# A change to a kernel

A Trainium2 kernel in raw Bass. Each change is traced through the code before it is run; then its result is given, and at the end why.

## The inputs

The reference program's inputs, by name, type and shape:

~~~text
x: float32 [32, 128, 1024]
ctx_4096: float32 [32, 128, 1024]
L0_xattn_Wq: float32 [128, 128]
L0_xattn_bq: float32 [128]
L0_xattn_Wk: float32 [128, 128]
L0_xattn_bk: float32 [128]
L0_xattn_Wv: float32 [128, 128]
L0_xattn_bv: float32 [128]
L0_xattn_Wo: float32 [128, 128]
L0_xattn_bo: float32 [128]
L0_xattn_gn_w: float32 [128]
L0_xattn_gn_b: float32 [128]
L1_xattn_Wq: float32 [1024, 1024]
L1_xattn_Aq: float32 [1024, 16]
L1_xattn_Bq: float32 [16, 1024]
L1_xattn_Wk: float32 [1024, 256]
L1_xattn_Ak: float32 [1024, 16]
L1_xattn_Bk: float32 [16, 256]
L1_xattn_Wv: float32 [1024, 256]
L1_xattn_Av: float32 [1024, 16]
L1_xattn_Bv: float32 [16, 256]
L1_xattn_Wo: float32 [1024, 1024]
L1_xattn_Ao: float32 [1024, 16]
L1_xattn_Bo: float32 [16, 1024]
~~~

## The kernel

This version passes the check below. Parts that the changes do not touch are left out, as marked.

~~~python
from contextlib import ExitStack
import concourse.bass as bass
from concourse import mybir
F32 = mybir.dt.float32
F32R = mybir.dt.float32r
BF16 = mybir.dt.bfloat16
ALU = mybir.AluOpType
ACT = mybir.ActivationFunctionType
AX_X = mybir.AxisListType.X
P = 128
BANK = 512
DMA = 16
def xattn_two_layers(nc, x, ctx_4096, ctx_turned, first_layer, wkv_in, w_units, factors_kv, factors_q, factors_o, out):
    B, E, L = x.shape
# ... lines 15 to 27 left out
    GB = 4
    NG = B // GB
    PAIRS = B // 2
    PRODUCTS = 7
# ... lines 32 to 37 left out
    with ExitStack() as ctx:
# ... lines 39 to 132 left out
        c_sb = sb("c_sb", [P, 4, BANK])
# ... lines 134 to 167 left out
        wo = [[tile_at(f"wo{m}_{part}", place[m], F32R) for part, place in enumerate((hi_place, lo_place))]
              for m in range(PRODUCTS)]
# ... lines 170 to 172 left out
        probT += [sb(f"probT{i}", [P, BANK]) for i in range(EARLY_PROBS, EARLY_PROBS + 2)]
        assert at[0] == hT_place + 2 * PIECE
        at[0] = q_place
        s2_sb = sb("s2_sb", [P, BANK])
        h_blk = [sb(f"h_blk{i}", [P, BANK]) for i in range(2)]
        lse_rows = sb("lse_rows", [P, 1, 2, P])
        at[0] = q_place + 4 * 2 * GB * 2 * P
        probT += [sb(f"probT{i}", [P, BANK]) for i in range(EARLY_PROBS + 2, PROBS)]
        h_blk += [sb(f"h_blk{i}", [P, BANK]) for i in (2, 3)]
        banks = [ctx.enter_context(nc.psum_tensor(f"bank{i}", [P, 2 * BANK], F32)) for i in range(4)]
        def bank(i):
            return banks[i // 2][:, i % 2 * BANK:(i % 2 + 1) * BANK]
        def f32(ap):
            return ap.bitcast(F32)
        wqT0, wkT0, woT0 = (w0T[:, i * P:(i + 1) * P] for i in range(3))
        S = {n: ctx.enter_context(nc.semaphore(n)) for n in (
            "const", "y_in0", "y_in1", "yT_in0", "yT_in1", "x_in0", "x_in1", "w_raw0", "w_raw1", "w_raw2", "first_in", "lora_in_kv", "lora_in_q", "lora_in_o",
            *(f"wkv_in{i}" for i in range(4)), "lora_a_hi", "lora_b_hi", "lora_a_dve", "lora_a_lo", "lora_b_lo",
            "bq_scaled", "score_bias",
            "prep_mm", "prep_merged", "prep_hi", "wkv_lo_pool", "wkv_lo_dve", "prep_lo",
            "wo_out0", "wo_out1", "wo_out2",
            "yT_hi", "yT_lo", "ysum", "gram_mm", "gram_m", "gram_h", "gram_turn", "gram", "t1_mm", "t1", "sbq",
            "s_mm", "s_sb", "s_max", "s_neg", "s_exp", "s_rec", "att", "n1_mm", "n1", "mix_mm",
            "mix", "mix_hi", "mix_lo", "att_bv", "xbias_mm", "xbias", "x_hi", "x_lo", "mx_mm", "bn", "agg", "st", "st_hi", "st_lo", "st_sum",
            "st1_mm", "dev", "nm", "st2", "st2_mm", "ve", "pow", "gsc", "gbi", "h", "kv_mm",
            "kv", "kv_keys", "kT_mm", "kT_hi", "kT", "h_out0", "h_out1", "kv_out0", "kv_out1", "stack_ones",
# ... lines 199 to 205 stand in the diff
            "ident_zero", "mask_zero", "ident", "above", "mask", "half", "avg", "stats"))}
        units = [("kv", c, 0) for c in range(NC)]
        units += [("q", c, half) for c in range(NC) for half in range(2)]
        units += [("o", *of) for c in range(GROUP) for of in ((c, 0), (c, 1), (c + GROUP, 1), (c + GROUP, 0))]
        N_UNITS = len(units)
        FIRST_Q, FIRST_O = NC, NC + 2 * NC
        def unit_of(b):
            return FIRST_Q + b - 1
        LOWER = (3, 5, 7)
        POOL_LOWER = tuple(n for n in range(NC) if n not in LOWER)
        FACTOR_ROWS, A_LOWER, B_LOWER = slice(0, 3 * HD), slice(HD, 2 * HD), slice(2 * HD, 3 * HD)
        MODULES = {"kv": 1, "q": 2, "o": 3}
        LATE_STATS = B - 3
        def raw_of(n):
            return (n - FIRST_Q) % RAW
        def raw_in(n):
            return DMA * ((n - FIRST_Q) // RAW + 1)
        def raw_piece(n):
            return wkv_raw[:, units[n][1], :] if n < FIRST_Q else w_raw[raw_of(n)][:]
        def prep_parts(n):
            m, c, half = units[n]
            raw = raw_piece(n)
            if m == "kv":
                return raw, wkv_hi[:, c, :], wkv_lo[:, c, :]
            hi, lo = (wq[:, half * GROUP:(half + 1) * GROUP, part, c, :].rearrange(
                "p j (g d) -> p g j d", g=GQ) for part in range(2))
# ... lines 232 to 273 left out
        def step_of(w):
            return divmod(w - QUERY_SLOTS, STEP)
# ... lines 276 to 291 left out
        for w in range(QUERY_SLOTS + STEP, END):
            i = len(half_slot)
            pair, of = step_of(w)
# ... lines 295 to 311 left out
        def again_slot(n):
            w = QUERY_SLOTS - AHEAD + n
            pair, i = step_of(w)
# ... lines 315 to 362 left out
        READS = PRODUCTS
        LAST_PRODUCT = (PAIRS - 1, PRODUCTS - 1)
# ... lines 365 to 389 left out
        for i in range(EARLY_HALVES, HALVES):
            query_load_at.setdefault(half_slot[i] - 11, []).append(i)
            query_sum_at.setdefault(half_slot[i] - 4, []).append(i)
        def stack_free(k):
            return half_slot[full_used[1 + k % 2] // GQ - 1] + 1
        for n in range(0, HALVES * GQ, 2):
            if n >= 2 * GQ:
                w = again_slot(n + 1 - 2 * GQ) + 1
            else:
                w = max(stack_free(n // GQ), again_slot(n) - (8 if n >= GQ else 22))
            again_load_at.setdefault(w, []).append(n)
        soonest = 0
        for k in range(HALVES):
            chunk = [k // (GB * NQ) in groups for groups in LOG_GROUPS].index(True)
            soonest = max(soonest, log_slot[chunk] + LOG_OUT + 1, again_slot(GQ * (k - 1) - 1) + 1 if k >= 2 else max(stack_free(k), again_slot(GQ * k) - 21))
            again_rows_at.setdefault(soonest, []).append(k)
        def score_column(k):
            return k % (GB * GB * NQ)
        def log_columns(chunk):
            first = LOG_GROUPS[chunk][0] % GB * GB * NQ
            return slice(first, first + GB * NQ * len(LOG_GROUPS[chunk]))
        def hT_tile(i):
            b, half = divmod(i, 2)
            return [hT[(b // GB + 1) % 2][:, b % GB // 2, part, GROUP * half:GROUP * (half + 1), b % 2 * P:(b % 2 + 1) * P]
                    for part in range(2)]
        def turned(i):
# ... lines 416 to 421 stand in the diff
            return slice(0, NC) if half is None else slice(4 * half, 4 * half + 4)
        def tensor_program(pe):
            def small_bank(*key):
                if key in small_freed:
                    name, count = small_freed[key]
                    pe.wait_ge(S[name], count)
                return small[key]
            def wait_yT(b, half):
                pe.wait_ge(S["yT_lo"], 2 * b + half + 1)
            def prep_product(n):
                m, c, half = units[n]
                ps = small_bank("prep", n)
                if n < 4:
                    pe.wait_ge(S["lora_a_dve"], 1)
                else:
                    pe.wait_ge(S["lora_a_lo"], MODULES[m])
                pe.wait_ge(S["lora_b_lo"], MODULES[m])
                pe.matmul(ps, lora[m][FACTOR_ROWS, c * P:(c + 1) * P],
                          lora[m][FACTOR_ROWS, HID + half * BANK:HID + (half + 1) * BANK],
                          start=True, stop=True).then_inc(S["prep_mm"], 1)
            def gram_products(b):
                if b:
                    pe.wait_ge(S["gram_m"], b)
                    pe.wait_ge(S["gram_h"], b)
                for c in range(NC):
                    if c % 4 == 0:
# ... lines 448 to 470 left out
            def stats_product(b):
                ps = small_bank("st", b)
                pe.wait_ge(S["const"], CONST["stats"])
                pe.wait_ge(S["st_lo"], b + 1)
                pe.matmul(ps[:, 0:4], ones_avg[:], st_split[:].rearrange("p a n -> p (a n)"), start=True,
                          stop=True).then_inc(S["st1_mm"], 1)
            def var_product(b):
                ps = small_bank("var", b)
                pe.wait_ge(S["st2"], b + 1)
                pe.matmul(ps[:, 0:1], f32(ones_avg[:]), st2, start=True, stop=True).then_inc(S["st2_mm"], 1)
            def t1_product(b):
                ps = small_bank("t1", b)
                pe.wait_ge(S["first_in"], DMA)
                pe.wait_ge(S["gram"], b + 1)
                pe.matmul(ps[:, 0:P], gram[:], wkT0, start=True, stop=True).then_inc(S["t1_mm"], 1)
            def score_product(b):
                ps = small_bank("s", b)
                pe.wait_ge(S["t1"], b + 1)
                pe.matmul(ps[:, 0:P], wqT0, t1[:], start=True, stop=False)
                pe.wait_ge(S["sbq"], b + 1)
                pe.matmul(ps[:, 0:P], s_bq[:], wkT0, start=False, stop=True).then_inc(S["s_mm"], 1)
            def n1_product(b):
                ps = small_bank("n1", b)
                pe.wait_ge(S["att"], b + 1)
                pe.matmul(ps[:, 0:P], att[:], woT0, start=True, stop=True).then_inc(S["n1_mm"], 1)
            def mix_product(b):
                ps = small_bank("mix", b)
                pe.wait_ge(S["n1"], b + 1)
                pe.matmul(ps[:, 0:P], wv0[:], n1[:], start=True, stop=True).then_inc(S["mix_mm"], 1)
            def bias_product(b):
                ps = small_bank("xbias", b)
                pe.wait_ge(S["att_bv"], b + 1)
                pe.matmul(ps[:, 0:2], woT0, att_bv[:], start=True, stop=True).then_inc(S["xbias_mm"], 1)
# ... lines 504 to 509 stand in the diff
            def mixed_x(b):
                if b == 0:
                    pe.wait_ge(S["prep_merged"], NC)
                if b >= 2:
                    pe.wait_ge(S["h"], b - 1)
                if b == B - 1:
                    pe.wait_ge(S["hT_lo"], 3)
                pe.wait_ge(S["mix_hi"], b + 1)
                for part, xs in ((0, x_hi), (0, x_lo), (1, x_hi)):
                    if part:
                        pe.wait_ge(S["mix_lo"], b + 1)
                    elif xs is x_hi:
                        pe.wait_ge(S["x_hi"], b + 1)
                    else:
                        pe.wait_ge(S["x_lo"], b + 1)
                    for half in range(2):
                        of = slice(half * BANK, (half + 1) * BANK)
                        m = pe.matmul(mixed_banks(b)[:, of], mix_split[:, part, :], xs[:, of],
                                      start=part == 0 and xs is x_hi, stop=part == 1)
                m.then_inc(S["mx_mm"], 1)
            def turn_h(i):
                b, half = divmod(i, 2)
                if turn_freed[i]:
                    pe.wait_ge(S["hT_lo"], turn_freed[i])
                elif turn_bank(i) == 3:
                    pe.wait_ge(S["gram_m"], B)
                    pe.wait_ge(S["gram_h"], B)
# ... lines 537 to 550 left out
                    pe.wait_ge(S["h"], B - 1)
                if quarter < 2:
                    pe.wait_ge(S["hT_lo"], 4 * both + 3 + quarter)
                u = quarter // 2
                for c in range(quarter % 2 * GROUP, quarter % 2 * GROUP + GROUP):
                    for part, of in ((0, 0), (1, 0), (0, 1)):
                        m = pe.matmul(bank(u)[:, 2 * both * P:2 * (both + 1) * P], wq[:, u, part, c, :], hT[1][:, both, of, c, :],
                                      start=c == 0 and part == 0 and of == 0, stop=c == NC - 1 and of == 1)
                if both and quarter % 2:
                    m.then_inc(S["q_mm"], 1)
            def project_q(w):
                u, quarter = divmod(w, 4)
                group, block = divmod(u, NC)
                if quarter == 0:
                    pe.wait_ge(S["hT_lo"], 8 * (group + 1))
                    if u - 2 < 4 * EARLY_BLOCKS:
                        pe.wait_ge(S["q_full"], u - 1)
                    else:
                        pe.wait_ge(S["q_late_lo"], u - 1 - 4 * EARLY_BLOCKS)
                for c in (2 * quarter, 2 * quarter + 1):
                    for part, of in ((0, 0), (1, 0), (0, 1)):
                        m = pe.matmul(bank(u % 2).rearrange("p (a n) -> p a n", a=2), wq[:, block, part, c, :],
                                      hT[(group + 1) % 2][:, :, of, c, :],
                                      start=c == 0 and part == 0 and of == 0, stop=c == NC - 1 and of == 1)
                if quarter == 3:
                    m.then_inc(S["q_mm"], 1)
# ... lines 577 to 583 stand in the diff
                        pe.wait_ge(S["o"], done + 6)
                    elif m >= 2:
                        pe.wait_ge(S["o"], done + m - 1)
                    elif pair:
                        pe.wait_ge(S["o"], done - 1 + m)
                    else:
                        pe.wait_ge(S["q_late_lo"], NC * NG - 1 + m - 4 * EARLY_BLOCKS)
                place, fresh = out_bank(pair, m), m in FRESH
                if (pair, m) == LAST_PRODUCT:
                    chunks, columns = range(GROUP), slice(part * 2 * P, (part + 1) * 2 * P)
                    if part == 1:
                        pe.wait_ge(S["o"], done + 7)
                        place, fresh = out_bank(pair, m - 1), True
                else:
                    chunks, columns = (2 * part, 2 * part + 1), slice(0, 4 * P)
                for c in chunks:
                    for of, w in ((0, 0), (0, 1), (1, 0)):
                        mm = pe.matmul(place[:, columns], op_of(pair, m)[:, of, c, :], wo[m][w][:, c, columns],
                                       start=fresh and c == 0 and of == 0 and w == 0,
                                       stop=c == GROUP - 1 and of == 1, skip_group_check=not fresh)
                if part == 0 and (pair, m) == LAST_PRODUCT:
                    mm.then_inc(S["o_mm"], 1)
                if part == 1:
                    mm.then_inc(S["o_mm"], 1)
            def scores_of_half(i):
                block, b = divmod(i, GB)
# ... lines 610 to 650 left out
            def scores_again(n):
# ... lines 652 to 656 left out
                else:
                    pe.wait_ge(S["st_exp"], n - 1)
# ... lines 659 to 662 left out
                pe.matmul(again_bank(n), k_stack[STACK_ROWS, 2 + k % 2, g, :],
                          again_stack(k)[STACK_ROWS, g, :, :].rearrange("p j n -> p (j n)"),
                          start=True, stop=True).then_inc(S["st_mm"], 1)
            def context(k, w):
# ... lines 667 to 676 left out
                pe.wait_ge(S["st_exp"], GQ * (k + 1))
# ... lines 678 to 680 left out
                m.then_inc(S["pv_mm"], 1)
            def keep_on(n):
                for _ in range(n):
                    pe.transpose(bank(3)[:, 3 * P:4 * P], ident[:], ident[:])
            pe.wait_ge(S["const"], CONST["ident"])
            keep_on(34)
            for n in range(4):
                prep_product(n)
            gram_products(0)
            prep_product(4)
            prep_product(5)
            turn_gram(0)
            prep_product(6)
            t1_product(0)
            kv_products(0, (0,))
            prep_product(7)
            kv_products(0, (1,))
            score_product(0)
            kv_products(0, (2, 4, 3))
            kv_products(0, (6, 5))
            n1_product(0)
            kv_products(0, (7,))
            mix_product(0)
            for b in range(1, B):
                last = b == B - 1
                gram_products(b)
                if b > 1:
                    prep_product(unit_of(b - 1))
# ... lines 709 to 716 stand in the diff
                kv_products(b, (3,))
                if last:
# ... lines 719 to 732 stand in the diff
                    var_product(b - 1)
                kv_products(b, (7,))
                if last:
                    turn_h(3)
            mixed_x(B - 1)
            turn_k(B - 1)
            for w in range(END):
                if w in half_at:
                    scores_of_half(half_at[w])
                if w < 4:
                    turn_h(turn_at[w])
                if w < 8:
                    project_first(w)
                elif w < QUERY_SLOTS:
                    project_q(w)
                else:
                    pair, i = step_of(w)
                    if i in PRODUCT_SLOTS:
                        project_o(pair, *PRODUCT_SLOTS[i])
                if w >= 4 and w in turn_at:
                    turn_h(turn_at[w])
                if w == 1:
                    stats_product(B - 1)
                if w == 2:
                    var_product(B - 1)
                if w in (3, 5):
# ... lines 759 to 766 left out
        def scalar_program(act):
# ... lines 768 to 802 left out
            def begin_gram(b):
                if b:
                    act.wait_ge(S["gram_turn"], b)
                    act.wait_ge(S["gram_h"], b)
# ... lines 807 to 867 left out
                if n == GB * GB * NQ * GQ:
                    act.wait_ge(S["lse"], 1)
                act.wait_ge(S["neg"], n + 1)
                for j in range(GROUP):
                    part = score_bank(n)[:, j * P:(j + 1) * P]
                    act.activation(part, part, ACT.Exp, bias=negs[:, n % NEGS, j:j + 1], scale=SCORE1,
                                   accum_out=sums[:, score_column(k), g, j:j + 1]).then_inc(S["exp"], 1)
            def logarithms(chunk):
                part = sums[:, log_columns(chunk), :, :].rearrange("p h g j -> p (h g j)")
                act.wait_ge(S["exp"], GQ * GROUP * GB * NQ * (LOG_GROUPS[chunk][-1] + 1))
                act.activation(part, part, ACT.Ln).then_inc(S["ln"], 1)
            def probabilities(n):
                k, g = divmod(n, GQ)
                if n == 0:
                    act.wait_ge(S["prep_mm"], N_UNITS)
                    act.wait_ge(S["h"], B)
                if prob_place[n] == EARLY_PROBS and not prob_freed[n]:
                    act.wait_ge(S["q_mm"], NC * NG)
                if prob_place[n] == EARLY_PROBS + 2 and not prob_freed[n]:
                    act.wait_ge(S["q_out1"], 3 * DMA * NC * NG // 4)
                if prob_freed[n]:
                    act.wait_ge(S["pv_mm"], prob_freed[n])
                act.wait_ge(S["st_mm"], n + 1)
                act.activation(probT[prob_place[n]][:], again_bank(n), ACT.Exp, scale=SCORE1).then_inc(S["st_exp"], 1)
            def evacuate_context(k):
                if k == 0:
# ... lines 894 to 900 stand in the diff
            round_factor("kv", False, 0)
            for half in range(2):
                round_yT(0, half)
            round_factor("kv", False, 1)
            prep_round(0)
            begin_gram(0)
            prep_round(1)
            sum_y(0)
            prep_round(2)
            scale_bias(0)
            for n in range(3, NC):
                prep_round(n)
            round_factor("q", False)
            softmax0(0)
            round_yT(1, 0)
            round_yT(1, 1)
            evacuate_n1(0)
            round_factor("q", True)
            evacuate_kv(0)
            split_x(0)
            for b in range(1, B):
                last = b == B - 1
                begin_gram(b)
                if b == 1:
                    sum_y(1)
                    round_mix(0)
# ... lines 927 to 935 left out
                if last:
# ... lines 937 to 942 left out
                if last:
# ... lines 944 to 947 left out
                if last:
# ... lines 949 to 968 left out
        def vector_program(dve):
            def lower_part(m, rows, of):
                return dve.tensor_tensor(lora[m][rows, of], lora_raw[m][rows, of], f32(lora[m][rows, of]), ALU.subtract)
# ... lines 972 to 974 left out
            def lower_b(m):
                dve.wait_ge(S["lora_b_hi"], MODULES[m])
                lower_part(m, B_LOWER, slice(HID, HID + COLS[m])).then_inc(S["lora_b_lo"], 1)
            def rest_yT(b, half):
# ... lines 979 to 982 left out
                dve.tensor_tensor(yT[b % 2][:, of, 1, :], yT_in[b % 2][:, of, :], f32(yT[b % 2][:, of, 0, :]),
                                  ALU.subtract).then_inc(S["yT_lo"], 1)
# ... lines 985 to 993 left out
            def begin_gram(b):
# ... lines 995 to 997 left out
                dve.tensor_tensor(gram[:], bank(3)[:, 0:P], gram_mixed[:], ALU.add).then_inc(S["gram_h"], 1)
            def finish_gram(b):
                dve.wait_ge(S["gram_h"], b + 1)
# ... lines 1001 to 1007 left out
            def weigh_bias(b):
                dve.wait_ge(S["att"], b + 1)
                dve.scalar_tensor_tensor(att_bias[:], att[:], 1.0, bias_rows[:, 2, :], ALU.mult, ALU.mult,
                                         accum_out=att_bv[:, b % 2:b % 2 + 1]).then_inc(S["att_bv"], 1)
# ... lines 1012 to 1026 left out
            def split_stats(b):
# ... lines 1028 to 1033 left out
                dve.tensor_tensor(st_split[:, 1, :], both_st, f32(st_split[:, 0, :]), ALU.subtract).then_inc(S["st_lo"], 1)
# ... lines 1035 to 1040 left out
            def deviation(b):
                mean = stat_sums[:, 0:1]
                dve.wait_ge(S["st_sum"], b + 1)
                dve.tensor_tensor(dev, st, mean, ALU.subtract).then_inc(S["dev"], 1)
                dve.tensor_tensor(nm[b % 2], xbias[b % 2], mean, ALU.subtract).then_inc(S["nm"], 1)
# ... lines 1046 to 1084 left out
            def rest_mix(b):
                dve.wait_ge(S["mix_hi"], b + 1)
                dve.tensor_tensor(mix_split[:, 1, :], mix[:], f32(mix_split[:, 0, :]), ALU.subtract).then_inc(S["mix_lo"], 1)
            def split_hT(i):
# ... lines 1089 to 1098 left out
                dve.tensor_tensor(lo, turned(i), f32(hi), ALU.subtract).then_inc(S["hT_lo"], 1)
            def rest_kT(b):
                dve.wait_ge(S["kT_hi"], b + 1)
                dve.tensor_tensor(kT_sb[b % 2][:, :, 1, :], small["kT", b][:, 0:KV].rearrange("p (q t) -> p q t", q=NQ),
                                  f32(kT_sb[b % 2][:, :, 0, :]), ALU.subtract).then_inc(S["kT"], 1)
            def keep_q(u):
# ... lines 1105 to 1111 left out
                if u == 2 * GROUP:
                    for last in range(N_UNITS - RAW, N_UNITS):
                        dve.wait_ge(S[f"wo_out{raw_of(last)}"], raw_out(last))
# ... lines 1115 to 1119 left out
            def split_q(u):
                pair, of = divmod(u, 2)
                hi, lo = (q_part[pair % 2][:, part, :, of, :] for part in range(2))
                made = bank(u % 2).rearrange("p (b n) -> p b n", b=GB)
# ... lines 1124 to 1126 left out
                dve.tensor_scalar(hi, made, 1.0, None, ALU.mult).then_inc(S["q_late_hi"], 1)
                dve.wait_ge(S["q_late_hi"], u + 1 - 4 * EARLY_BLOCKS)
                dve.tensor_tensor(lo, made, f32(hi), ALU.subtract).then_inc(S["q_late_lo"], 1)
# ... lines 1130 to 1140 left out
                    dve.wait_ge(S["exp"], GQ * (n - NEGS + 1))
                dve.wait_ge(S["max"], n + 1)
                dve.tensor_scalar(negs[:, n % NEGS, :], largest, -SCORE1, None, ALU.mult).then_inc(S["neg"], 1)
            def log_sums(chunk):
                part, top = (t[:, log_columns(chunk), :, :].rearrange("p h g j -> p (h g j)") for t in (sums, maxes))
                dve.wait_ge(S["max"], GROUP * GB * NQ * (LOG_GROUPS[chunk][-1] + 1))
                dve.wait_ge(S["ln"], chunk + 1)
                dve.scalar_tensor_tensor(top, part, 1.0 / SCORE1, top, ALU.mult, ALU.add).then_inc(S["lse"], 1)
            def log_split(chunk):
                groups = len(LOG_GROUPS[chunk])
                tile = lse_rows if chunk >= 2 else lse_first
                hi, lo = (tile[:, 0:groups, part, :] for part in range(2))
                rows = bank(3)[:, 0:groups * P].rearrange("p (a n) -> p a n", a=groups)
                if chunk % 2:
                    dve.wait_ge(S[f"lse_out{chunk - 1}"], DMA)
                elif chunk:
                    dve.wait_ge(S["q_out0"], 3 * DMA * NC * NG // 4)
                dve.wait_ge(S["lse_mm"], chunk + 1)
                dve.tensor_scalar(hi.bitcast(F32R), rows, 1.0, None, ALU.mult).then_inc(S["lse_hi"], 1)
                dve.wait_ge(S["lse_hi"], chunk + 1)
                dve.tensor_tensor(lo.bitcast(F32R), rows, hi, ALU.subtract).then_inc(S["lse_lo"], 1)
            def out_lo(m, half):
                of = slice(2 * half, 2 * half + 2)
                if half == 0:
                    dve.wait_ge(S["wo_mix"], (1, 4, 4, 3, 2, 3, 4)[m])
                    dve.wait_ge(S["wo_hi"], 2 * (m + 1))
# ... lines 1167 to 1174 stand in the diff
                    dve.wait_ge(S["c"], 4 * pair + {0: 1, 1: 2, 6: 4}[m])
                if PRODUCTS * pair + m >= OPS:
                    dve.wait_ge(S["o_mm"], PRODUCTS * pair + m - OPS + 1)
                elif m == 1:
                    dve.wait_ge(S["lse_out1"], DMA)
# ... lines 1180 to 1192 stand in the diff
                        dve.wait_ge(S["q_out0"], 3 * DMA * NC * NG // 4)
                    dve.wait_ge(S["comb"], 4 * pair + 1)
                    dve.tensor_tensor(s2_sb[:], a22, a11, ALU.subtract).then_inc(S["comb"], 1)
                elif which == 3:
# ... lines 1197 to 1203 stand in the diff
                done, products = READS * pair, PRODUCTS * pair
                block = (0, 0, 1, 2, 2, 1, 3)[which]
                made = out_bank(pair, which)
                if which in (0, 2, 3, 6):
                    dve.wait_ge(S[f"h_blk{block}"], DMA * (pair + 1))
                else:
                    dve.wait_ge(S["o"], done + {1: 1, 4: 4, 5: 3}[which])
                halves = [slice(half * 2 * P, (half + 1) * 2 * P) for half in range(2)]
                if (pair, which) == LAST_PRODUCT:
                    for half, columns in enumerate(halves):
                        dve.wait_ge(S["o_mm"], products + PRODUCTS + half)
                        if half:
                            dve.wait_ge(S["o"], done + 6)
                        dve.tensor_tensor(h_blk[block][:, columns], out_bank(pair, which - half)[:, columns],
                                          h_blk[block][:, columns], ALU.add).then_inc(S["o"], 1)
                else:
                    dve.wait_ge(S["o_mm"], products + which + 1)
                    dve.tensor_tensor(h_blk[block][:], made, h_blk[block][:], ALU.add).then_inc(S["o"], 1)
                    if (pair, which) == (PAIRS - 1, 4):
                        dve.wait_ge(S["h_blk3"], DMA * PAIRS)
                        dve.tensor_tensor(h_blk[3][:, halves[1]], made[:, halves[1]], h_blk[3][:, halves[1]],
                                          ALU.add).then_inc(S["o"], 1)
            def prep_lower(n):
                raw, hi, lo = prep_parts(n)
                dve.wait_ge(S["prep_hi"], n + 1)
                dve.tensor_tensor(lo, raw, f32(hi), ALU.subtract).then_inc(S["wkv_lo_dve"], 1)
            lower_b("kv")
# ... lines 1231 to 1249 left out
            prep_merge(6)
            prep_merge(7)
            prep_lower(3)
            softmax0_begin(0)
            prep_lower(5)
            softmax0_end(0)
            weigh_bias(0)
            prep_lower(7)
            rest_yT(1, 0)
            rest_yT(1, 1)
            add_mix(0)
            lower_a("q")
            for b in range(1, B):
                last = b == B - 1
                begin_gram(b)
                finish_gram(b)
                evacuate_t1(b)
                if b > 1:
                    prep_merge(unit_of(b - 1))
                if b == 1:
                    rest_mix(0)
                if b - 2 == LATE_STATS:
                    norm_scale(b - 2)
                softmax0_begin(b)
                rest_kT(b - 1)
# ... lines 1275 to 1289 stand in the diff
                    norm_factors(b - 2)
                deviation(b - 1)
                if last:
                    split_hT(1)
# ... lines 1294 to 1299 stand in the diff
                    split_hT(2)
                    norm_scale(b - 1)
                    split_hT(3)
            rest_kT(B - 1)
            partition_stats(B - 1)
            for w in range(END + 1):
                last_of_group = turn_at.get(w - 1, 0) % 8 == 7
                if last_of_group:
                    split_hT(turn_at[w - 1])
                for n in maxima_at.get(w, ()):
                    maxima(n)
                if w - 1 in turn_at and not last_of_group:
                    split_hT(turn_at[w - 1])
                if w == 2:
                    sum_stats(B - 1)
                    deviation(B - 1)
                if w == 3:
                    norm_factors(B - 1)
                if w == 4:
                    norm_scale(B - 1)
                if w in (4, 6):
                    prep_merge(N_UNITS - 2 + w // 6)
                if w == 6:
                    keep_q(0)
                if w % 4 == 0 and 8 <= w <= QUERY_SLOTS:
                    u = w // 4 - 1
# ... lines 1326 to 1337 left out
                pair, i = step_of(w)
# ... lines 1339 to 1371 left out
        def gpsimd_program(pool):
# ... lines 1373 to 1387 left out
            def prep_rest(n):
                raw, hi, lo = prep_parts(n)
                pool.wait_ge(S["prep_hi"], n + 1)
                pool.tensor_tensor(lo, raw, f32(hi), ALU.subtract).then_inc(S["wkv_lo_pool" if n < FIRST_Q else "prep_lo"], 1)
            def out_sum(made, a, b):
                for c in range(GROUP):
                    done = pool.tensor_tensor(made[:, c, :], a[:, c, :], b[:, c, :], ALU.subtract)
# ... lines 1395 to 1398 left out
                for i in range(2):
                    pool.wait_ge(S[f"wo_in{i}"], DMA)
                pool.wait_ge(S["q_mm"], used + 2)
                out_sum(w_sum[3], b12, b11)
                pool.wait_ge(S["wo_in2"], DMA)
                pool.wait_ge(S["wo_mix"], 1)
                out_sum(b12, b22, b12)
                pool.wait_ge(S["q_mm"], used + 3)
                out_sum(w_sum[2], b22, w_sum[3])
                pool.wait_ge(S["wo_in3"], DMA)
                pool.wait_ge(S["q_mm"], used + 4)
                pool.wait_ge(S["wo_mix"], 3)
                out_sum(w_sum[6], b21, w_sum[2])
            def lower_q(u):
                pair, of = divmod(u, 2)
                block, j = divmod(u, GROUP)
                hi, lo = (q_part[pair % 2][:, part, :, of, :] for part in range(2))
                made = q_full[full_stack(block)][:, j, :].rearrange("p (b n) -> p b n", b=GB)
                if u == 0:
                    pool.wait_ge(S["mx_mm"], B)
                if u == 2:
                    for i in range(2):
                        pool.wait_ge(S[f"h_out{i}"], DMA * B // 2)
                if pair >= 2 and of == 0:
                    pool.wait_ge(S[f"q_out{pair % 2}"], 3 * DMA * (pair // 2))
                pool.wait_ge(S["q_full"], u + 1)
# ... lines 1425 to 1430 stand in the diff
                pool.wait_ge(S["q_in"], DMA * (i - EARLY_HALVES + 1))
                hi, lo = (q_in[:, part, :] for part in range(2))
                pool.tensor_tensor(q_late[i % 2][:].rearrange("p j n -> p (j n)"), hi, lo, ALU.add).then_inc(
                    S["q_late"], 1)
            def sum_keys(i):
                if i >= 2:
                    pool.wait_ge(S["sc_mm"], GQ * (i - 1))
                pool.wait_ge(S[f"k_in{i % 2}"], 2 * DMA * (i // 2 + 1))
                pool.tensor_tensor(k_full[i % 2][:], k_in[i % 2][:, 0, :], k_in[i % 2][:, 1, :], ALU.add).then_inc(
                    S["k_full"], 1)
            def power(b):
                pool.wait_ge(S["ve"], b + 1)
                pool.tensor_tensor(rstd, ve, minus_half[:], ALU.pow).then_inc(S["pow"], 1)
            def lower_a(m, first=0):
                of = slice(first, HID)
                pool.wait_ge(S["lora_a_hi"], {"kv": 2, "o": 4}[m])
                pool.tensor_tensor(lora[m][A_LOWER, of], lora_raw[m][A_LOWER, of], f32(lora[m][A_LOWER, of]),
                                   ALU.subtract).then_inc(S["lora_a_lo"], 1)
                pool.wait_ge(S["lora_a_lo"], MODULES[m])
            def lower_b(m):
                of = slice(HID, HID + COLS[m])
                pool.wait_ge(S["lora_b_hi"], MODULES[m])
                pool.tensor_tensor(lora[m][B_LOWER, of], lora_raw[m][B_LOWER, of], f32(lora[m][B_LOWER, of]),
                                   ALU.subtract).then_inc(S["lora_b_lo"], 1)
                pool.wait_ge(S["lora_b_lo"], MODULES[m])
            def lower_x(b):
                pool.wait_ge(S["x_hi"], b + 1)
                pool.tensor_tensor(x_lo[:], x_in[b % 2][:], f32(x_hi[:]), ALU.subtract).then_inc(S["x_lo"], 1)
# ... lines 1459 to 1465 left out
            for b in range(1, B):
                if 0 <= b - 2 < LATE_STATS:
                    power(b - 2)
                lower_x(b)
                if b == 2:
                    pool.wait_ge(S["x_lo"], b + 1)
                    lower_a("o")
                if b == 5:
                    pool.wait_ge(S["x_lo"], b + 1)
                    lower_b("o")
                if b > 1 and unit_of(b - 1) < FIRST_O:
                    prep_rest(unit_of(b - 1))
                if b - 1 >= LATE_STATS:
                    power(b - 1)
            power(B - 1)
            pool.wait_ge(S["prep_mm"], N_UNITS)
            pool.wait_ge(S["h"], B)
            pool.memset(k_stack[LSE_ROWS, 2:4, :, :].bitcast(F32), -1.0).then_inc(S["stack_ones"], 1)
            pool.wait_ge(S["stack_ones"], 1)
            for w in range(LAST_EARLY):
                for i in key_sum_at.get(w, ()):
                    sum_keys(i)
                if w >= 8 and w % 4 == 1 and w // 4 - 1 < 4 * EARLY_BLOCKS:
                    lower_q(w // 4 - 2)
                if w == 4 * 4 * EARLY_BLOCKS + 5:
                    lower_q(4 * EARLY_BLOCKS - 1)
            out_weights()
            for w in range(LAST_EARLY, END):
                for i in key_sum_at.get(w, ()):
# ... lines 1495 to 1500 stand in the diff
            def load_yT(b):
                if b >= B:
                    return
                if b >= 2:
                    sp.wait_ge(S["yT_lo"], 2 * (b - 1))
                sp.dma_start(yT_in[b % 2][:], ctx_turned[b]).then_inc(S[f"yT_in{b % 2}"], DMA)
            def load_y(b):
                if b >= B:
                    return
                if b >= 2:
                    sp.wait_ge(S["ysum"], b - 1)
                sp.dma_start(y_in[b % 2][:], ctx_4096[b]).then_inc(S[f"y_in{b % 2}"], DMA)
            def load_x(b):
                if b >= B:
                    return
                if b >= 2:
                    sp.wait_ge(S["x_hi"], b - 1)
                    sp.wait_ge(S["x_lo"], b - 1)
                sp.dma_start(x_in[b % 2][:], x[b]).then_inc(S[f"x_in{b % 2}"], DMA)
            def load_raw(n):
                if n >= N_UNITS:
                    return
                i = raw_of(n)
                if FIRST_Q + RAW <= n < FIRST_O + RAW:
                    sp.wait_ge(S["prep_lo"], n - RAW - FIRST_Q + 1)
                elif n >= FIRST_O + RAW:
# ... lines 1527 to 1564 left out
            def wait_queries(k):
                last = queries_out(k)
                for pair in (last - 1, last):
# ... lines 1568 to 1593 left out
            def load_again(n):
                k, g = divmod(n, GQ)
                if n >= 2 * GQ:
                    sp.wait_ge(S["st_mm"], n + 2 - 2 * GQ)
# ... lines 1598 to 1602 left out
            def load_rows(k):
                group, of = divmod(k, GB * NQ)
                chunk = [group in groups for groups in LOG_GROUPS].index(True)
                if k >= 2:
                    sp.wait_ge(S["st_mm"], GQ * (k - 1))
# ... lines 1608 to 1614 left out
            def load_values(k):
                b, q = divmod(k, NQ)
                if k >= 2:
                    sp.wait_ge(S["pv_mm"], k - 1)
# ... lines 1619 to 1626 left out
            def load_wo(i):
                for last in range(N_UNITS - RAW, N_UNITS):
                    sp.wait_ge(S[f"wo_out{raw_of(last)}"], raw_out(last))
# ... lines 1630 to 1693 left out
            for w in range(END + 2):
                pair, i = step_of(w)
# ... lines 1696 to 1811 left out
~~~

## The check

Each version is built for the chip and then run in the instruction-level simulator with its race detector on. The run must end, and the outputs must be finite and agree with the reference within bounds. A version can fail by a data race, a semaphore race, a deadlock, NaN or inf, wrong values, a read of memory that it has not written, or a refusal by the build. The simulator fills memory that was never written with NaN and refuses most reads of bytes that still belong to an earlier tile. The race detector takes semaphore waits and drains, with what follows from them, as order. Queue order serves between TensorE's matmuls and transposes, except in the row-tile case below; on another engine it does not order a compute instruction's write after an earlier compute instruction's read, whatever the distance. It also counts as data races, when nothing orders them, two engines on one PSUM bank and 32-partition quadrant, reads included; two matmuls from different row tiles of one tiling mode into one bank and quadrant; and two Pool instructions in which different Q7 cores both read or both write the same 16 partitions, the cores being counted from each operand's start partition. A wait on an engine's compute instruction covers its earlier compute instructions. Most reads of SBUF or PSUM bytes last written under another tensor's name are refused, padding included.

## Change 1, to the kernel above

~~~diff
--- before.py
+++ after.py
@@ -199,7 +199,7 @@
             "h_in0", "h_in1", "hT_mm", "hT_hi", "hT_lo", "q_mm", "q_full", "q_hi", "q_lo", "q_late_hi", "q_late_lo", "k_in0", "k_in1", "k_full", "q_in", "q_late", "q_out0", "q_out1",
             *(f"again_in{i}" for i in range(4)), "rows_in0", "rows_in1", "v_in0", "v_in1", "sc_mm", "max", "neg", "exp",
             "ln", "lse", "lse_mm", "lse_hi", "lse_lo", "lse_out0", "lse_out1", "lse_out2", "lse_out3",
-            "st_mm", "st_exp", "pv_mm", "c", "comb", "op_hi", "op_lo", "o_mm", "o",
+            "st_mm", "st_exp", "pv_mm", "c", "comb", "op_hi", "op_lo", "op_lo_pool", "o_mm", "o",
             "wo_in0", "wo_in1", "wo_in2", "wo_in3", "wo_hi", "wo_lo", "wo_mix",
             "h_blk0", "h_blk1", "h_blk2", "h_blk3", "out0", "out1", "out2", "out3")}
         CONST = {n: i + 1 for i, n in enumerate((
@@ -416,6 +416,12 @@
             return bank(turn_bank(i)).rearrange("p (c n) -> p c n", c=GROUP)
         def op_of(pair, m):
             return op[(PRODUCTS * pair + m) % OPS]
+        POOL_OPS = (4, 5, 6)
+        def op_source(m):
+            return {0: (c_sb[:, 0, :], 0), 1: (c_sb[:, 1, :], 0), 2: (s2_sb[:], 2), 3: (c_sb[:, 2, :], 3),
+                    4: (c_sb[:, 0, :], 1), 5: (c_sb[:, 1, :], 4), 6: (c_sb[:, 3, :], 0)}[m]
+        def lower_ops(pair, m):
+            return (4 * pair + min(m + 1, 4), 3 * pair + max(m - 3, 0))
         def op_part(pair, m, part):
             return op_of(pair, m)[:, part, :, :].rearrange("p j n -> p (j n)")
         def yT_chunks(half):
@@ -504,6 +510,8 @@
             def turn_k(b):
                 ps = small_bank("kT", b)
                 pe.wait_ge(S["kv_keys"], b + 1)
+                if b < B - 1:
+                    pe.wait_ge(S["gram_h"], b + 2)
                 for c in range(KV // P):
                     m = pe.transpose(ps[:, c * P:(c + 1) * P], kv_sb[b % 2][:, c * P:(c + 1) * P], ident[:])
                 m.then_inc(S["kT_mm"], 1)
@@ -577,7 +585,10 @@
             def project_o(pair, m, part):
                 done = READS * pair
                 if part == 0:
-                    pe.wait_ge(S["op_lo"], PRODUCTS * pair + m + 1)
+                    if m in POOL_OPS:
+                        pe.wait_ge(S["op_lo_pool"], lower_ops(pair, m)[1])
+                    else:
+                        pe.wait_ge(S["op_lo"], lower_ops(pair, m)[0])
                     if pair == 0:
                         pe.wait_ge(S["wo_lo"], 2 * (m + 1))
                     if (pair, m) == LAST_PRODUCT:
@@ -709,8 +720,8 @@
                 kv_products(b, (0,))
                 turn_gram(b)
                 kv_products(b, (1,))
+                turn_k(b - 1)
                 t1_product(b)
-                turn_k(b - 1)
                 kv_products(b, (2,))
                 score_product(b)
                 mixed_x(b - 1)
@@ -719,14 +730,17 @@
                     turn_h(0)
                 kv_products(b, (4,))
                 n1_product(b)
-                if b % 2:
-                    bias_product(b)
                 kv_products(b, (5,))
                 if last:
                     turn_h(1)
+                if b % 2:
+                    bias_product(b)
                 mix_product(b)
+                if last:
+                    stats_product(b - 1)
                 kv_products(b, (6,))
-                stats_product(b - 1)
+                if not last:
+                    stats_product(b - 1)
                 if last:
                     turn_h(2)
                 if b - 1 >= LATE_STATS:
@@ -894,7 +908,10 @@
                     act.wait_ge(S["hT_mm"], 2 * B)
                 if k >= 4:
                     act.wait_ge(S["comb"], 4 * (k // 4 - 1) + (1, 4, 3, 2)[k % 4])
-                    act.wait_ge(S["op_lo"], PRODUCTS * (k // 4 - 1) + (5, 6, 4, 7)[k % 4])
+                    by_vector, by_pool = lower_ops(k // 4 - 1, (4, 5, 3, 6)[k % 4])
+                    act.wait_ge(S["op_lo"], by_vector)
+                    if by_pool:
+                        act.wait_ge(S["op_lo_pool"], by_pool)
                 act.wait_ge(S["pv_mm"], k + 1)
                 act.copy(c_sb[:, k % 4, :], context_bank(k)).then_inc(S["c"], 1)
             round_factor("kv", True)
@@ -1167,8 +1184,7 @@
                 dve.tensor_tensor(wo[m][1][:, of, :], wo_raw[m][:, of, :], f32(wo[m][0][:, of, :]),
                                   ALU.subtract).then_inc(S["wo_lo"], 1)
             def split_op(pair, m):
-                tile, made = {0: (c_sb[:, 0, :], 0), 1: (c_sb[:, 1, :], 0), 2: (s2_sb[:], 2), 3: (c_sb[:, 2, :], 3),
-                              4: (c_sb[:, 0, :], 1), 5: (c_sb[:, 1, :], 4), 6: (c_sb[:, 3, :], 0)}[m]
+                tile, made = op_source(m)
                 if made:
                     dve.wait_ge(S["comb"], 4 * pair + made)
                 else:
@@ -1180,13 +1196,15 @@
                 elif m:
                     dve.wait_ge(S["q_mm"], NC * NG)
                 dve.tensor_scalar(op_part(pair, m, 0), tile, 1.0, None, ALU.mult).then_inc(S["op_hi"], 1)
+                if m in POOL_OPS:
+                    return
                 dve.wait_ge(S["op_hi"], PRODUCTS * pair + m + 1)
                 dve.tensor_tensor(op_part(pair, m, 1), tile, f32(op_part(pair, m, 0)), ALU.subtract).then_inc(S["op_lo"], 1)
             def combine(pair, which):
                 a11, a12, a21, a22 = (c_sb[:, i, :] for i in range(4))
                 if which == 1:
                     dve.wait_ge(S["c"], 4 * pair + 4)
-                    dve.wait_ge(S["op_lo"], PRODUCTS * pair + 1)
+                    dve.wait_ge(S["op_lo"], 4 * pair + 1)
                     dve.tensor_tensor(a11, a11, a21, ALU.subtract).then_inc(S["comb"], 1)
                 elif which == 2:
                     if pair == 0:
@@ -1197,7 +1215,7 @@
                     dve.wait_ge(S["comb"], 4 * pair + 2)
                     dve.tensor_tensor(a21, a21, a22, ALU.add).then_inc(S["comb"], 1)
                 else:
-                    dve.wait_ge(S["op_lo"], PRODUCTS * pair + 2)
+                    dve.wait_ge(S["op_lo"], 4 * pair + 2)
                     dve.wait_ge(S["comb"], 4 * pair + 3)
                     dve.tensor_tensor(a12, a12, s2_sb[:], ALU.subtract).then_inc(S["comb"], 1)
             def add_out(pair, which):
@@ -1275,15 +1293,11 @@
                 softmax0_end(b)
                 if b % 2:
                     weigh_bias(b)
-                if b == 1:
-                    lower_b("q")
                 partition_stats(b - 1)
                 rest_yT(b + 1, 0)
                 if last:
                     split_hT(0)
                 add_mix(b)
-                if b % 2 == 0:
-                    weigh_bias(b)
                 rest_yT(b + 1, 1)
                 sum_stats(b - 1)
                 if 0 <= b - 2 < LATE_STATS:
@@ -1294,6 +1308,10 @@
                 rest_mix(b)
                 if 0 <= b - 2 < LATE_STATS:
                     norm_scale(b - 2)
+                if b == 1:
+                    lower_b("q")
+                if b % 2 == 0:
+                    weigh_bias(b)
                 if b - 1 >= LATE_STATS:
                     norm_factors(b - 1)
                 if last:
@@ -1425,6 +1443,10 @@
                 pool.tensor_copy(hi, made).then_inc(S["q_hi"], 1)
                 pool.wait_ge(S["q_hi"], u + 1)
                 pool.tensor_tensor(lo, made, f32(hi), ALU.subtract).then_inc(S["q_lo"], 1)
+            def lower_op(pair, m):
+                pool.wait_ge(S["op_hi"], PRODUCTS * pair + m + 1)
+                pool.tensor_tensor(op_part(pair, m, 1), op_source(m)[0], f32(op_part(pair, m, 0)), ALU.subtract).then_inc(
+                    S["op_lo_pool"], 1)
             def sum_queries(i):
                 if i >= EARLY_HALVES + 2:
                     pool.wait_ge(S["sc_mm"], GQ * (i - 1))
@@ -1495,6 +1517,9 @@
                     sum_keys(i)
                 for i in query_sum_at.get(w, ()):
                     sum_queries(i)
+                pair, i = step_of(w)
+                if 0 <= pair and i in (2, 3, 4):
+                    lower_op(pair, i + 2)
         def sync_program(sp):
             def load_factor(m):
                 sp.dma_start(lora_raw[m][FACTOR_ROWS, :], FACTORS[m]).then_inc(S[f"lora_in_{m}"], DMA)
~~~

### Trace

1. Inventory, in diff order.
- Semaphore `op_lo_pool` is added.
- `POOL_OPS`, `op_source` and `lower_ops` are added.
- `turn_k` gains a `gram_h` wait for b < B-1.
- `project_o` picks `op_lo` or `op_lo_pool`.
- In the PE loop, `turn_k(b-1)` moves ahead of `t1_product(b)`. `bias_product` moves behind `kv_products(b,(5,))` and `turn_h(1)`. For the last b, `stats_product` moves ahead of `kv_products(b,(6,))`.
- `evacuate_context` uses split counts on `c_sb`.
- `split_op` takes its source from `op_source` and returns early for m = 4, 5, 6.
- `combine` uses 4 per pair in place of 7.
- On DVE, `lower_b("q")` and the even `weigh_bias` move later.
- Pool gains `lower_op`, called at step slots 2, 3, 4.

2. Counts of the split. DVE raises `op_lo` for m = 0..3, four a pair; Pool raises `op_lo_pool` for m = 4, 5, 6, three a pair. `lower_ops(0,0)` = (1,0), (0,3) = (4,0), (0,4) = (4,1), (0,6) = (4,3); for pair 1, m=5 gives (8,5). The second Pool increment of pair 1 is 3+2 = 5, so the numbers match. Each semaphore has one raising engine in the printed lines, so no foreign increment meets these waits.

3. Does Pool read the source and the high part before they exist? `lower_op` waits `op_hi >= 7*pair+m+1`. For pair 0, m=5 that is 6, raised by the DVE instruction that reads the same tile. DVE has by then waited for `comb` or `c`, and those waits reach Pool through `op_hi`. The wait closes it.

4. Operand legality. `c_sb` and `op` are not PSUM tensors (`c_sb` comes from `sb`). The Trainium skill (PSUM) says GpSimd cannot touch PSUM, and nothing here asks it to. All three operands start at partition 0 on 128 partitions, so core k keeps its own sixteen. `lower_q` already subtracts an `f32(hi)` view on Pool with the same form.

5. Reuse of an `op` slot. DVE overwrites the high part after `o_mm >= 7*pair+m-OPS+1`. Where that product's m is in `POOL_OPS`, it waited for `op_lo_pool`, which follows Pool's read and write; otherwise it waited for `op_lo`. First-use waits on DVE stand before `op_hi`, so they also precede Pool's write of the low part.

6. Does ACT overwrite `c_sb` too early? For k = 4 (pair 0, block 0), `comb >= 1`, `op_lo >= 4` and `op_lo_pool >= 1`. Block 0 is read by combine 2 as well, whose count is 2. But `op_lo` 4 is op 3, which waited `comb >= 3`, so combine 2 is covered. The high read of op 4 is covered by Pool's `op_hi` wait. For k = 5: `comb >= 4`, pool 2. For k = 6: `comb >= 3`, `op_lo >= 4`, and `by_pool` is 0, rightly skipped, as block 2 has no Pool reader. For k = 7: pool 3, and combine 3 is covered by `op_lo` 4. For the last pair the same terms are offset by 4 and 3 a pair.

7. `combine`. Which 1 writes a11 after `op_lo >= 4*pair+1` (op 0). Which 4 writes a12 after 4*pair+2 (op 1). Which 2 overwrites `s2_sb`: it waits `comb >= 4*pair+1`, and that combine followed op 0 of this pair, behind op 2 and combine 4 of the previous pair. Pool never reads `s2_sb`. No read is left open.

8. PE side. `op_lo_pool` covers both parts of the operand. Bank reuse goes by `o` waits: `done+m-1` for m >= 2. Products 4 to 6 lose the direct `op_lo` wait, but each bank has its own `o` wait.

9. Can Pool block itself or miss an op? Its calls need LAST_EARLY <= QUERY_SLOTS+2 and no step beyond the last pair. Those constants are left out. `0 <= pair` guards the part before QUERY_SLOTS. PE runs `project_o` for any pair in `range(END)`, which speaks against an extra full step. Pool waits at slots 2 to 4 for highs, and high 6 needs product 7*pair+6-OPS. `sum_queries` is set four slots before use. OPS and DVE's slots are left out, so a cycle cannot be shown.

10. `turn_k(b-1)` ahead of t1. For b = 1 it waits `gram_h >= 2`. DVE raises that in `begin_gram(1)`, fed by `gram_products(1)` and `turn_gram(1)`, both earlier on PE. So this wait is reachable. For b = B the condition is off, and only B increments exist. Formerly `t1_product` supplied `gram >= b+1`. Does kT share a bank with something that `finish_gram` reads? `gram_h` covers the DVE read of bank 3; the table behind `small` and `small_freed` is left out, so no conflict can be named.

11. `bias_product` and the last iteration. Order n1, bias, mix is kept. DVE raises `att_bv` directly after `softmax0_end(b)` for odd b, so its wait is met. `turn_h(1)` now stands before bias; could it wait for a DVE split that waits for xbias? That depends on `turn_freed[1]` and `partition_stats`, left out. `stats_product` needs `st_lo >= b`, and nothing visible in that chain needs `kv_products(b,(6,))`.

12. Even `weigh_bias` later. It reads `att`; the next writer comes in iteration b+1, after `finish_gram(b+1)` waits `gram_h >= b+2`, a DVE increment behind the read, so the write is ordered. `att_bv[:,0]` was last read by `bias_product(b-1)`, issued before `mix_product(b-1)`, whose result `add_mix(b-1)` takes. The consumer runs at b+1 and waits `att_bv >= b+2`, counts still in order.

13. `lower_b("q")` at the end of b = 1: the first query unit is `prep_product(unit_of(1))` at b = 2, waiting `lora_b_lo >= 2`. DVE reaches it without needing that product. Pool's third increment at b = 5 follows `prep_rest` of query units, which depend on that count 2, so the increments are ordered.

14. Weighing. No printed line gives a fault. The riskiest new access is ACT's overwrite of `c_sb` beside Pool's read, closed by `act.wait_ge(S["op_lo_pool"], by_pool)`. What remains is a bank conflict or a cycle through the unseen tables around `turn_k`, `turn_h(1)` and Pool's slots. The forecast is that the version passes.

Verdict before the run: it passes the check (chance of passing: 69 in 100).

### Result

The version passed the check.

## Why change 1 passed

A near version failed with a data race:

~~~text
PsumBankConflict: PSUM bank conflict (core 0): PE WRITE(bank1) and the earlier DVE READ(bank1) both use PSUM bank 3, partitions 0-31, and nothing orders them: the earlier instruction is DVE instruction #31 and engine PE is only synchronized with DVE instructions through #29.
Prior Instruction I-12639 : DVE TensorTensor wait:S[gram_m]>=2 out=[dt.float32@gram_79_set:[[128, 128], [1, 128]]] in=[dt.float32@bank1_set+512:[[1024, 128], [1, 128]], dt.float32@gram_mixed_78_set:[[128, 128], [1, 128]]] op=AluOpType.add  update:S[gram_h]++1
[cut]
~~~

From that version to this one:

~~~diff
--- before.py
+++ after.py
@@ -511,4 +511,6 @@
                 ps = small_bank("kT", b)
                 pe.wait_ge(S["kv_keys"], b + 1)
+                if b < B - 1:
+                    pe.wait_ge(S["gram_h"], b + 2)
                 for c in range(KV // P):
                     m = pe.transpose(ps[:, c * P:(c + 1) * P], kv_sb[b % 2][:, c * P:(c + 1) * P], ident[:])
~~~

The change moves `turn_k(b - 1)` ahead of `t1_product(b)`. Before, the transposes followed `pe.wait_ge(S["gram"], b + 1)`. That count comes after the Vector add of `begin_gram(b)`, since `finish_gram` waits on `gram_h`. The move takes this cover away.

The near version failed there. Its message gives a PE write to PSUM bank 3 against the DVE add that reads `bank(3)[:, 0:P]`, waits `gram_m` >= 2 and raises `gram_h`. This is `begin_gram(1)`, DVE #31, while PE was ordered only through #29. The two versions differ only in the wait in `turn_k`, so the write is its first one, from `turn_k(0)` in iteration 1.

The call in iteration b passes b-1, so the new line waits `gram_h` >= (b-1)+2 = b+1, exactly that add's increment; in iteration 1 it is 2. The last call, `turn_k(B - 1)`, skips it: B+1 would never come, and `t1_product(B - 1)` has already waited `gram` >= B.

The deciding rule comes from the check and the message: two engines on one bank and 32-partition quadrant need an order, reads included. The Trainium skill's PSUM page also makes this a real collision on trn2.

The Pool split holds too: `lower_ops` counts 4 and 3 per pair, and before overwriting `c_sb` ACT waits on `op_lo`, and on `op_lo_pool` wherever `by_pool` is not 0 (it is 0 only for k = 6, whose block Pool does not read).

The trace in hindsight. Step 10 decided it only in part. It saw that `t1_product` used to supply the `gram` wait and that `gram_h` covers the read, but left the kT conflict open; the message names it as bank 3. In its "fed by `gram_products(1)` and `turn_gram(1)`", `turn_gram(1)` is unsupported: the message shows that add with a wait on `gram_m`, and the lines of `turn_gram` are left out. Step 14 ranked the `c_sb` overwrite riskiest, while the demonstrated risk was the moved `turn_k`. The counts in steps 2, 6, 7 and 13 recount correctly. Steps 8, 9, 11 and 12 rest partly on left-out lines. The pass settles for this check their doubts over Pool's slots, `turn_h(1)` and `add_mix`.

To carry over. When a TensorE write to PSUM is moved ahead of another product, check whether that product's wait also ordered another engine's read of the same bank and quadrant, and recount the replacement wait for the shifted argument and the last call.
